# A change to a kernel

A Trainium2 kernel in raw Bass. Each change is traced through the code before it is run; then its result is given, and at the end why.

## The inputs

From the reference program:

~~~python
kernel_name = 'mk_gnn_ffn_d4_gnn_r32_be2b57'
~~~

The reference program's inputs, by name, type and shape:

~~~text
x: float32 [625, 768]
src: int32 [20000]
dst: int32 [20000]
L0_gnn_W1s: float32 [768, 768]
L0_gnn_b1s: float32 [768]
L0_gnn_W1d: float32 [768, 768]
L0_gnn_b1d: float32 [768]
L0_gnn_attn1: float32 [8, 96]
L0_gnn_ln1_w: float32 [768]
L0_gnn_ln1_b: float32 [768]
L0_gnn_Wos: float32 [768, 768]
L0_gnn_bos: float32 [768]
L0_gnn_Wod: float32 [768, 768]
L0_gnn_bod: float32 [768]
L0_gnn_attno: float32 [1, 768]
L0_gnn_lno_w: float32 [768]
L0_gnn_lno_b: float32 [768]
L0_ffn_router_w: float32 [768, 8]
L0_ffn_router_b: float32 [8]
L0_ffn_w1: float32 [8, 768, 3072]
L0_ffn_b1: float32 [8, 3072]
L0_ffn_w2: float32 [8, 3072, 768]
L0_ffn_b2: float32 [8, 768]
L1_gnn_W1: float32 [1024, 768]
L1_gnn_att_src1: float32 [8, 128]
L1_gnn_att_dst1: float32 [8, 128]
L1_gnn_b1: float32 [1024]
L1_gnn_W2: float32 [768, 1024]
L1_gnn_att_src2: float32 [1, 768]
L1_gnn_att_dst2: float32 [1, 768]
L1_gnn_b2: float32 [768]
L1_ffn_w_in: float32 [128, 768]
L1_ffn_g_in: float32 [768]
L1_ffn_w_out: float32 [768, 64]
L1_ffn_g_out: float32 [64]
L2_gnn_W: float32 [768, 768]
L2_gnn_b: float32 [768]
L2_ffn_gate_w: float32 [768, 6]
L2_ffn_gate_b: float32 [6]
L2_ffn_w1: float32 [6, 768, 96]
L2_ffn_b1: float32 [6, 96]
L2_ffn_w2: float32 [6, 96, 768]
L2_ffn_b2: float32 [6, 768]
L3_gnn_W1: float32 [768, 768]
L3_gnn_a_src1: float32 [4, 192]
L3_gnn_a_dst1: float32 [4, 192]
L3_gnn_b1: float32 [768]
L3_gnn_W2: float32 [768, 768]
L3_gnn_a_src2: float32 [4, 192]
L3_gnn_a_dst2: float32 [4, 192]
L3_gnn_b2: float32 [768]
L3_ffn_router_w: float32 [8, 768]
L3_ffn_router_b: float32 [8]
L3_ffn_expert_w: float32 [8, 768, 768]
L3_ffn_expert_b: float32 [8, 768]
~~~

## The kernel

This version passes the check below. Parts that the changes do not touch are left out, as marked.

~~~python
from contextlib import ExitStack
import numpy as np
import concourse.bass as bass
from concourse import mybir
F32 = mybir.dt.float32
BF16 = mybir.dt.bfloat16
F16 = mybir.dt.float16
F32R = mybir.dt.float32r
I32 = mybir.dt.int32
U32 = mybir.dt.uint32
ACT = mybir.ActivationFunctionType
ALU = mybir.AluOpType
AX_X = mybir.AxisListType.X
P = 128
SPLIT = 112
N = 625
R = 125
T = N // R
D = 768
KD = D // P
E = 20000
ET = -(-E // P)
EU = 12
SLOTS = 8
CH = 8
NQ = T * T
# ... lines 27 to 32 stand in the diff
FC = 2
NG = FF // (P * FC)
G1 = KD * FC * P + FC
G2 = FC * D
TU = 256
NU = 8 + (2 * N - 8) // TU
LOGITS0 = 16 * 2 * 9
SLOTS0 = 16 * (2 * NU + 1)
SU = TU // P
TURN = (6, 7, 0)
NP = (T - 1) * R + P
G3 = KD // 2 * D
HALF = 313
HALVES = ((0, HALF), (HALF, N))
NEGBIG = -1.0e30
TINY = 1.0e-16
LN_EPS = 1.0e-5
ROUND = 12582912.0
def count_segments():
    out = []
    for c in range(T):
        a, end = c * N, (c + 1) * N
        while a < end:
            b = min(end, (a // 512 + 1) * 512)
            out.append((c, a, b, a % 512 == 0))
            a = b
    return out
HEADS = [
    dict(h=8, c=96, kind="table"),
    dict(h=1, c=768, kind="table"),
    dict(h=8, c=128, kind="gat"),
    dict(h=1, c=768, kind="gat"),
    dict(h=1, c=768, kind="average"),
    dict(h=4, c=192, kind="gat"),
    dict(h=4, c=192, kind="gat"),
]
LINEARS = [
    (6, 768, 0), (6, 768, 0), (6, 768, 1), (6, 768, 1),
    (6, 1024, 3), (8, 768, 4), (6, 768, 6),
    (6, 768, 8), (6, 768, 9),
]
TR_CHUNKS = [6, 6, 6, 6, 8, 6, 6, 6, 6, 6, 6]
LINEARS_DONE = [2, 4, 5, 6, 7, 8, 9]
MB3 = 6 * T
ROOTS = 13
NOT_NORMS = (6, 7, 9)
def root_count(n, t):
    i = [k for k in range(ROOTS) if k not in NOT_NORMS].index(n)
    if n == 2:
        return T * i + 2 * t + 1
    if n == 3:
        return T * (i - 1) + 2 * t + 2
    return T * i + t + 1
def unit_place(n):
    if n == 0:
        return lambda s: (s % 8, s // 8)
    return lambda s: (s // T, s % T)
def units_before(n, kinds):
    return sum(T * s["h"] for s in HEADS[:n] if s["kind"] in kinds)
def build(nc, ins, out):
    ctx = ExitStack()
    with ctx:
        def sb(name, shape, dt=F32):
            return ctx.enter_context(nc.sbuf_tensor(name, shape, dt))
        def sem(name):
            return ctx.enter_context(nc.semaphore(name))
        def wait(eng, s, value):
            if isinstance(value, int) and value <= 0:
# ... lines 101 to 115 left out
        with ExitStack() as early:
            early.enter_context(nc.sbuf_tensor("unsplit", [P, 3584], F32))
            turned = early.enter_context(nc.sbuf_tensor("turned", [P, 3, 2 * P], F32R))
            early.enter_context(nc.sbuf_tensor("between", [P, 2 * 6144 - 2 * T * GW - 3584 - 6 * P], F32))
            large_rows = early.enter_context(nc.sbuf_tensor("large_rows", [P, 2, T, GW], F32R))
            small_rows = early.enter_context(nc.sbuf_tensor("small_rows", [P, 2, T, 1024], F32R))
        WB = sb("WB", [P, 2 * 6144])
        O = sb("O", [P, T, 1024])
        F = sb("F", [P, T, 1024])
        PB = sb("PB", [P, 3840])
# ... lines 126 to 129 left out
        NEG = sb("NEG", [P, T, N])
# ... lines 131 to 169 left out
        iotaU = sb("iotaU", [P, NU + 1])
        before = sb("before", [R, R])
        pick = sb("pick", [R, 3, T, 8])
        place_of = sb("place_of", [R, T, 8])
        slotf = sb("slotf", [R, 2, T])
        slots = sb("slots", [R, 2, T], I32)
        plan = sb("plan", [P, 5, 8])
        emptyf = sb("emptyf", [P, NU])
        paired = sb("paired", [P, NU])
        empty = sb("empty", [P, NU], I32)
        uexpf = sb("uexpf", [P, NU + 1])
        uexp = sb("uexp", [P, NU + 1], I32)
        nunits = sb("nunits", [P, 1], I32)
        b1c = sb("b1c", [P, 2, FC])
        Fz = F[:, :, :].rearrange("p t c -> p (t c)")
        Oz = O[:, :, :].rearrange("p t c -> p (t c)")
        XTz = XT[:, :, :].rearrange("p k n -> p (k n)")
        iota = XTz[:, 6 * N:7 * N]
        iota16 = XTz[:, 7 * N:7 * N + P // 2].bitcast(F16)
        earlier = XTz[:, 4688:4688 + P]
        given = idx[:, 0:2 * ET].rearrange("p (t k) -> p t k", k=2)
        blocks = idx[:, 0:2 * ES].rearrange("p (t k) -> p t k", k=2)
        Wz = W[:, :, :].rearrange("p a b -> p (a b)")
        PTz = PT[:, :, :, :].rearrange("p a b c -> p (a b c)")
        member = WB[:, 4608:4608 + (NQ * ET + 1) // 2].bitcast(BF16)[:, 0:NQ * ET].rearrange("p (b t) -> p b t", b=NQ)
        running = Fz[:, 3072:3072 + (NQ * ET + 1) // 2].bitcast(BF16)[:, 0:NQ * ET].rearrange("p (b t) -> p b t", b=NQ)
        spread = Oz[:, 0:NQ * ET].rearrange("p (b t) -> p b t", b=NQ)
        block_of = Fz[:, 2048:2048 + 2 * ET].rearrange("p (k t) -> p k t", k=2)
        bucket = Fz[:, 2370:2370 + ET]
        in_bucket, tiles_in, upto, until, lead, ends = [Fz[:, 2700 + 32 * k:2700 + 32 * k + NQ] for k in range(6)]
        tile_of, place_in, src1, dst1 = [F[:, k, GW:GW + ET] for k in range(4)]
        ohq = [(O if b < 15 else F)[:, b % 15 // 3 if b < 15 else 4, GW + 64 * (b % 3):GW + 64 * (b % 3) + 64].bitcast(F16)
               for b in range(NB)]
        ohv = [(Wz[:, D + EW * b:D + EW * (b + 1)] if b < 9 else PTz[:, EW * (b - 9):EW * (b - 8)] if b < 15
                else XTz[:, 4800:4800 + EW]).bitcast(F16) for b in range(NB)]
        block_at = Wz[:, D:D + 2 * ES].rearrange("p (k t) -> p k t", k=2)
        idT = Wz[:, 1300:1300 + 2 * P].bitcast(F16).rearrange("p (g n) -> p g n", g=2)
        oht = [O[:, k % 5, GW + 128 + 64 * (k // 5):GW + 192 + 64 * (k // 5)].bitcast(BF16) for k in (0, 1, 2, 3, 4)] \
            + [O[:, k, GW + 64 * j:GW + 64 * (j + 1)].bitcast(BF16) for k, j in ((2, 0), (2, 1), (3, 0))]
        ohs = [F[:, 1 + k % 4, GW + 64 * (k // 4):GW + 64 * (k // 4) + 64].bitcast(BF16) for k in range(8)]
        tgap = [O[:, k, GW:GW + P].bitcast(F16) for k in range(2)]
        tails = F[:, 0, GW + 152:GW + 152 + 8 * EU].rearrange("p (u h) -> p u h", u=EU)
        spread_ids = [WB[:, 1024 * b:1024 * (b + 1)].bitcast(F16) for b in range(2)]
        prod = [WB[:, 2048 + D * b:2048 + D * (b + 1)] for b in range(2)]
        ohT = [turned[0:R, b, :] for b in range(3)]
        large = [large_rows[0:R, 1 - side] for side in range(2)]
        little = [small_rows[0:R, 1 - side] for side in range(2)]
        ltile = WB[0:R, 0:10000].rearrange("p (u n h) -> p u n h", u=2, h=8)
        ltile1 = WB[0:R, 0:T * N].rearrange("p (t n) -> p t n", t=T)
        blank = NEG[:, :, :].rearrange("p t n -> p (t n)")[:, 0:D * 2]
        wlin = [WB[:, (0 if n % 2 else 7680) if n < 4 else 6144 * (n % 2):][:, 0:6144 if n >= 4 else 4608]
                for n in range(9)]
        TMP = W[:, :, :].rearrange("p a b -> p (a b)")[0:R, 0:1024]
        TMP2 = W[:, :, :].rearrange("p a b -> p (a b)")[0:R, 1024:2048]
        uw3 = [C[:, :, :].rearrange("p t n -> p (t n)")[:, 0:G3], NEG[:, :, :].rearrange("p t n -> p (t n)")[:, 0:G3]]
        hidT = WB[0:64, 3072:3072 + N].rearrange("p (t n) -> p t n", t=T)
        uout = Fz[:, 256:256 + SU * D].rearrange("p (s d) -> p s d", s=SU)
        urows = Fz[:, 256 + SU * D:256 + 2 * SU * D].rearrange("p (s d) -> p s d", s=SU)
        hid = Fz[:, 256 + 2 * SU * D:256 + 2 * SU * D + 2 * FC * TU].rearrange("p (u n) -> p u n", u=2)
        uw1 = [XN[:, :, :].rearrange("p t d -> p (t d)")[:, G1 * u:G1 * (u + 1)] for u in range(2)]
        uw2 = [PB[:, G2 * u:G2 * (u + 1)] for u in range(2)]
        ysmall = XTz[0:P // 2, 0:D].rearrange("p (h d) -> p h d", h=2)
        picked = [PB[:, 0:T * D].rearrange("p (t d) -> p t d", t=T), O[:, :, 0:D]]
        def mask(of=None):
            return (of or NEG)[0:R, :, :].rearrange("p t n -> p (t n)")
        def par(slot, width, w=None):
            return PB[0:R, slot * width:slot * width + (w or width)]
# ... lines 237 to 244 stand in the diff
        s_idx = sem("edges_loaded")
        s_rowt = sem("bucket_counts_ready")
        s_roff = sem("bucket_offsets_in_psum")
        s_place = sem("edge_places_ready")
        s_q = sem("place_onehots_ready")
        s_val = sem("tile_values_ready")
        s_pm = sem("edges_moved")
        s_sorted = sem("sorted_edges_ready")
        s_keys = sem("table_keys_ready")
        s_idt = sem("targets_turned")
        s_idc = sem("targets_copied")
        s_idw = sem("turned_targets_stored")
        s_idb = [sem(f"target_spread{b}_loaded") for b in range(2)]
        s_za = sem("first_columns_added")
        s_wa = sem("first_columns_weighed")
        s_tt = sem("turned_onehots_ready")
        s_zp = sem("target_rows_added")
        s_zero = sem("zeros_ready")
        s_low = sem("low_values_ready")
        s_zeroed = sem("logit_tables_zeroed")
        s_zslots = sem("slot_tables_zeroed")
        s_oh = sem("onehots_ready")
        s_odd = sem("odd_target_onehots_ready")
        s_ohu = sem("onehots_used")
        s_cnt = sem("counts_ready")
        s_link = sem("vector_link")
        s_mh = sem("minus_half_ready")
        s_var = sem("variances_ready")
        s_rstd = sem("rstds_ready")
        s_mom = sem("row_variances_ready")
        s_root = sem("row_rstds_ready")
        s_rows = sem("rows_ready")
        s_trp = sem("transposed_in_psum")
        s_trc = sem("transposed_copied")
        s_par = sem("params_loaded")
        s_pfree = sem("params_used")
        s_wl = [sem(f"linear_weights{u}") for u in range(2)]
        s_linp = sem("linear_in_psum")
        s_line = sem("linear_evacuated")
        s_frow = sem("table_rows_ready")
        s_gat = [sem(f"slot_outputs_gathered{t}") for t in range(T)]
        s_tc = sem("linear_parts_copied")
        s_zr = sem("last_columns_cleared")
        s_tg = sem("turned_gaps_ready")
        s_hi = sem("table_rows_rounded")
        s_lo = sem("table_rows_split")
        s_whole = sem("table_rows_whole")
        s_mul = sem("edge_products_ready")
        s_hd = sem("edge_head_sums_ready")
        s_lg = sem("edge_logits_ready")
        s_sc = [sem(f"edge_logits_scattered{k}") for k in range(SLOTS)]
        s_alt = [sem(f"second_edge_logits_scattered{k}") for k in range(SLOTS)]
        s_lt = [sem(f"logit_tile_loaded{u}") for u in range(2)]
        s_att = sem("attention_terms_ready")
        s_astp = sem("terms_transposed")
        s_ast = sem("terms_copied")
        s_bc = sem("source_terms_broadcast")
        s_many = sem("counts_above_zero_ready")
        s_ln = sem("logarithms_ready")
        s_v = sem("edge_terms_ready")
        s_lm = sem("masked_logits_ready")
        s_e = sem("exps_ready")
        s_p = sem("weights_ready")
        s_tp = sem("weights_transposed")
        s_pt = sem("weights_copied")
        s_op = sem("sums_in_psum")
        s_out = sem("sums_evacuated")
# ... lines 312 to 393 left out
        def _(sp):
# ... lines 395 to 397 left out
            def params(g):
                wait(sp, s_pfree, g)
                width, names = PARAMS[g]
                for k, name in enumerate(names):
                    n = ins[name].shape[1]
                    sp.dma_start(PB[:, k * width:k * width + n], ins[name].to_broadcast([P, n]))\
                      .then_inc(s_par, 16)
            def fill_tables():
                sp.wait_ge(s_zero, 1)
                zeros = NEG[:, :, :].rearrange("p t n -> p (t n)")
# ... lines 408 to 552 left out
        def _(pool):
# ... lines 554 to 599 left out
            pool.memset(NEG[:], 0.0).then_inc(s_zero, 1)
# ... lines 601 to 630 left out
            def units_from(u):
                with pool.If(units > u):
                    unit_store(u)
                    if u + 1 < NU:
                        units_from(u + 1)
            units_from(1)
            pool.wait_ge(s_left, 1)
            for t in range(T):
                for k in range(2):
                    pool.indirect_dma_start(
                        out=picked[k][0:R, t, :], out_offset=None, in_=slot_outs,
                        in_offset=bass.IndirectOffsetOnAxis(ap=slots[:, k, t:t + 1], axis=0)).then_inc(s_gat[t], 16)
            for n in range(4, ROOTS):
                rsqrt(n)
        @block.tensor
        def _(pe):
            def bucket_offsets():
                pe.wait_ge(s_rowt, 1)
                pe.wait_ge(s_trc, 2 * T)
                pe.matmul(PS[:, 0, 0:NQ], earlier, in_bucket, start=True, stop=True)
                pe.matmul(PS[:, 0, 32:32 + NQ], ones[:], in_bucket, start=True, stop=True).then_inc(s_roff, 1)
            def move_edges(a, b):
                pe.wait_ge(s_trc, 2 * T)
                for t in range(a, min(b, ET)):
                    pe.wait_ge(s_q, t + 1)
                    pe.wait_ge(s_val, t + 1)
                    pe.matmul(PS[:, 0, 0:2 * EW], ohq[t % NB], ohv[t % NB], start=t == 0, stop=t == ET - 1)\
                      .then_inc(s_pm, 1)
            def turn_targets():
                pe.wait_ge(s_sorted, 1)
                for k in range(2):
                    pe.transpose(PS[:, 1, k * P:(k + 1) * P], idf[:, 1 - k, 0:P], ident[:])
                    tr = pe.transpose(PS[0:ES - P, 1, (2 + k) * P:(3 + k) * P], idf[:, 1 - k, P:ES], ident[:])
                tr.then_inc(s_idt, 1)
            def blocks_of(q):
                n = min(4, ES - 4 * q)
                _, got = nc.values_load_multi_w_load_instructions(
                    idx[0:1, 8 * q:8 * q + 2 * n], engines=[mybir.EngineType.PE], min_val=0, max_val=T - 1,
                    skip_runtime_bounds_check_because="the sort gives blocks of real rows, and unfilled places block 0")
                return [(got[2 * k], got[2 * k + 1]) for k in range(n)]
            def node_rows(out, i, cd, cs, a, b, first=True):
                for side, c in ((0, cs), (1, cd)):
                    for part in (large, little):
                        mm = pe.matmul(out, ohT[i % 3][:, (1 - side) * P:(2 - side) * P],
                                       part[side][:, bass.ds(c, 1), a:b].rearrange("p o n -> p (o n)"),
                                       start=first, stop=side == 1 and part is little, skip_group_check=True)
                        first = False
                return mm
            def first_edges():
                pe.wait_ge(s_line, 2 * T * 2)
                pe.wait_ge(s_zero, 1)
                for bank in (2, 3, 4, 5, 6, 0, 1):
                    if bank == 0:
                        pe.wait_ge(s_sorted, 1)
                    if bank == 1:
                        pe.wait_ge(s_idc, 1)
                    pe.matmul(PS[:, bank, :], NEG[:, 0, 0:P], iota[:, 0:512], start=True, stop=False,
                                   skip_group_check=True)
                pe.wait_ge(s_lo, 2 * T)
                now, then = None, blocks_of(0)
                for i in range(ES):
                    if i % 4 == 0:
                        now = then
                    cs, cd = now[i % 4]
                    wait(pe, s_zr, i)
                    pe.wait_ge(s_oh, i + 1)
                    if i % 2:
                        pe.wait_ge(s_odd, i // 2 + 1)
# ... lines 699 to 709 stand in the diff
                pe.wait_ge(s_lo, 4 * T)
                now, then = None, blocks_of(0)
                for i in range(ES):
                    if i % 4 == 0:
                        now = then
                    cs, cd = now[i % 4]
                    pe.wait_ge(s_tt, ES + i + 1)
                    if i >= 4:
                        pe.wait_ge(s_hd, ES + i - 3)
                    node_rows(zw[i % 4][:, 0, 0:HB], i, cd, cs, 0, HB)
                    if i % 4 == 1 and i // 4 + 1 < EW // 4:
                        then = blocks_of(i // 4 + 1)
                    node_rows(zw[i % 4][:, 1, 0:GW - HB], i, cd, cs, HB, GW).then_inc(s_zp, 1)
            def transpose_rows(n, src):
                per = TR_CHUNKS[n] // 2
                for t in range(T):
                    pe.wait_ge(s_rows, T * n + t + 1)
                    for half in range(2):
                        g = 2 * T * n + 2 * t + half
                        wait(pe, s_trc, g - 3)
                        for k in range(per):
                            kk = half * per + k
                            tr = pe.transpose(PS[:, g % 4, k * R:(k + 1) * R],
                                              src[0:R, t, kk * P:(kk + 1) * P], ident[0:R, 0:R])
                        tr.then_inc(s_trp, 1)
            def linear(n, between=None):
                kc, width, m = LINEARS[n]
                w = wlin[n][:, 0:kc * width].rearrange("p (k c) -> p k c", k=kc)
                hw = width // 2
                pe.wait_ge(s_wl[n % 2], 16 * (n // 2 + 1))
                for t in range(T):
                    pe.wait_ge(s_trc, 2 * T * m + 2 * t + 2)
                    for half in range(2):
                        g = 2 * T * n + 2 * t + half
                        wait(pe, s_line, g - 3)
                        for k in range(kc):
                            mm = pe.matmul(PS[0:R, 4 + g % 4, 0:hw], XT[:, k, t * R:(t + 1) * R],
                                           w[:, k, half * hw:(half + 1) * hw], start=(k == 0), stop=(k == kc - 1))
                        mm.then_inc(s_linp, 1)
                    if between:
                        between(t)
            def attend(n):
                h, c, kind = HEADS[n]["h"], HEADS[n]["c"], HEADS[n]["kind"]
                soft = units_before(n, ("table", "gat"))
                gat = units_before(n, ("gat",))
                every = units_before(n, ("table", "gat", "average"))
                gats = sum(s["kind"] == "gat" for s in HEADS[:n])
                heads = sum(s["h"] for s in HEADS[:n] if s["kind"] == "gat")
                units = T * h
                place = unit_place(n)
                def broadcast(head):
                    wait(pe, s_v, gat + T * head)
                    for a, b in ((0, 512), (512, N)):
                        mm = pe.matmul(PSz[0:R, a:b], ident[0:h, head:head + 1].to_broadcast([h, R]),
                                       AT[0:h].rearrange("h t n -> h (t n)")[:, a:b], start=True, stop=True)
                    mm.then_inc(s_bc, 1)
                def turn(s):
                    t = place(s)[1]
                    if kind == "average":
                        src = C[0:R, t, :]
                    else:
                        pe.wait_ge(s_e, soft + s + 1)
                        src = W[0:R, s % 4, :]
                    wait(pe, s_pt, every + s - 1)
                    for b in range(T):
                        tr = pe.transpose(PSz[0:R, 1024 * (1 + s % 2) + b * P:1024 * (1 + s % 2) + b * P + R],
                                          src[:, b * R:(b + 1) * R], ident[0:R, 0:R])
                    tr.then_inc(s_tp, 1)
# ... lines 778 to 847 left out
            def mixture0():
# ... lines 849 to 860 left out
                def first(u, g, columns=TU):
# ... lines 862 to 900 left out
                def groups(u, columns):
                    for g in range(NG - 1):
                        first(u, g + 1, columns)
# ... lines 904 to 909 left out
                def unit(u):
# ... lines 911 to 918 left out
                    first(u + 1, 0)
# ... lines 920 to 923 left out
                first(0, 0)
# ... lines 925 to 1010 left out
            pe.wait_ge(s_mixd, T)
            mixture0()
            transpose_rows(3, XN)
            linear(4)
            attend(2)
            transpose_rows(4, O)
            linear(5)
            attend(3)
            bit_layer()
            transpose_rows(6, XN)
            linear(6)
            attend(4)
            transpose_rows(7, XN)
            route(1, 7)
            mix_bias(1)
            pe.wait_ge(s_mixd, 2 * T)
            mixture1()
            transpose_rows(8, XN)
            linear(7)
            attend(5)
            transpose_rows(9, O)
            linear(8)
            attend(6)
            transpose_rows(10, XN)
            route(2, 10)
            mix_bias(2)
            pe.wait_ge(s_mixd, 3 * T)
            mixture2()
        @block.scalar
        def _(act):
            def transpose_rows(n):
                per = TR_CHUNKS[n] // 2
                for t in range(T):
                    for half in range(2):
                        g = 2 * T * n + 2 * t + half
                        act.wait_ge(s_trp, g + 1)
                        act.copy(XT[:, half * per:(half + 1) * per, t * R:(t + 1) * R],
                                 PS[:, g % 4, 0:per * R].rearrange("p (k n) -> p k n", k=per)).then_inc(s_trc, 1)
            def round_table(g, side, tiles):
                for k, t in tiles:
                    act.wait_ge(s_frow, 2 * T * g + T * side + t + 1)
                    if k:
                        act.wait_ge(s_linp, 2 * T * (2 * g + k))
                    act.copy(large[side][:, t, :], (F, O)[side][0:R, t, 0:GW]).then_inc(s_hi, 1)
            def round_tables(g):
                round_table(g, 0, [(1, t) for t in range(T)])
                round_table(g, 1, [(0, t) for t in range(1, T)] + [(2, 0)])
            def turned_targets():
                act.wait_ge(s_idt, 1)
                act.copy(idT[:, 0, :], PS[:, 1, 0:2 * P])
                act.copy(idT[0:ES - P, 1, :], PS[0:ES - P, 1, 2 * P:4 * P]).then_inc(s_idc, 1)
            def edge_parts(g):
                chunks = -(-ES // CH)
                def turned_gap(i):
                    q = g * chunks + i // CH
                    if i % CH == 0:
                        act.wait_ge(s_idb[q % 2], 16 * (q // 2 + 1))
                    if i >= 2:
                        act.wait_ge(s_tt, ES * g + i - 1)
                    act.activation(tgap[i % 2][0:R], spread_ids[q % 2][0:R, i % CH * 2 * P:(i % CH + 1) * 2 * P],
                                   ACT.Abs, bias=node[0:R], scale=-1.0).then_inc(s_tg, 1)
                def turned_onehot(i):
                    act.wait_ge(s_tg, ES * g + i + 1)
                    wait(act, s_zp, ES * g + i - 2)
                    act.activation(ohT[i % 3], tgap[i % 2][0:R], ACT.Relu, bias=ones[0:R, 0:1],
                                   scale=-1.0).then_inc(s_tt, 1)
                turned_gap(0)
                turned_gap(1)
                turned_onehot(0)
                turned_onehot(1)
                for i in range(ES):
                    if g == 0:
                        act.wait_ge(s_za, i + 1)
                    else:
# ... lines 1085 to 1097 stand in the diff
                act.wait_ge(s_many, n + 1)
                act.activation(mask(), mask(), ACT.Ln).then_inc(s_ln, 1)
            def attend(n):
                h, kind = HEADS[n]["h"], HEADS[n]["kind"]
                soft = units_before(n, ("table", "gat"))
                every = units_before(n, ("table", "gat", "average"))
                gats = sum(s["kind"] == "gat" for s in HEADS[:n])
                heads = sum(s["h"] for s in HEADS[:n] if s["kind"] == "gat")
                units = T * h
                place = unit_place(n)
                if kind == "gat":
                    act.wait_ge(s_astp, gats + 1)
                    act.copy(AT[0:h], PSz[0:h, 0:T * P].rearrange("h (t n) -> h t n", t=T)[:, :, 0:R])\
                       .then_inc(s_ast, 1)
                for s in range(units + 2):
                    if kind == "gat" and s < units:
                        head, t = place(s)
                        act.wait_ge(s_bc, heads + head + 1)
                        wait(act, s_tp, every + s - 3)
                        act.activation(W[0:R, s % 4, :], PSz[0:R, 0:N], ACT.Identity, scale=-1.0,
                                       bias=a_d[:, t, head:head + 1]).then_inc(s_v, 1)
                    if kind != "average" and 1 <= s <= units:
                        v = s - 1
                        act.wait_ge(s_lm, soft + v + 1)
                        act.activation(W[0:R, v % 4, :], W[0:R, v % 4, :], ACT.Exp,
                                       bias=mn[:, v % 4:v % 4 + 1], scale=-1.0,
                                       accum_out=den[:, v % 4:v % 4 + 1]).then_inc(s_e, 1)
                    if s >= 2:
                        v = s - 2
                        act.wait_ge(s_tp, every + v + 1)
                        wait(act, s_op, every + v - 1)
                        act.copy(PT[0:R, v % 2],
                                 PSz[0:R, 1024 * (1 + v % 2):1024 * (1 + v % 2) + T * P]
                                 .rearrange("p (b n) -> p b n", b=T)[:, :, 0:R]).then_inc(s_pt, 1)
                    if n == 1 and s >= h + 3 and (s - 3) % h == 0:
                        elu_exp(n, (s - 3) // h - 1)
                for t in {0: range(T), 1: [T - 2, T - 1]}.get(n, []):
                    elu_exp(n, t)
            def elu_exp(g, t):
                act.wait_ge(s_neg, T * g + t + 1)
                act.activation(par(t % 2, D), par(t % 2, D), ACT.Exp).then_inc(s_elu, 1)
            def route(n):
                act.wait_ge(s_gap, n + 1)
                act.activation(gate[:, 1, :], gate[:, 0, :], ACT.Exp)
                e = N_EXP[n]
                for t in range(T):
                    a = act.activation(comb2[:, t, 0:e], LG[:, t, 0:e], ACT.Exp, bias=gate[:, 2, t:t + 1],
                                       accum_out=gate[:, 3, t:t + 1])
                a.then_inc(s_gex, 1)
            def mix_bias(n):
                act.wait_ge(s_mbt, n + 1)
                act.copy(AT[0:8], PSz[0:8, 0:T * P].rearrange("h (t n) -> h t n", t=T)[:, :, 0:R])\
                   .then_inc(s_mbc, 1)
            def mixture0():
                def round_rows(u):
                    for b in range(KD // 2):
                        act.wait_ge(s_ut, u * (KD // 2) + b + 1)
                        act.copy(urowsT2[:, 0, 2 * b * TU:2 * (b + 1) * TU], PS[:, TURN[b], 0:2 * TU]).then_inc(s_uc, 1)
                def round_first(u, g):
                    act.wait_ge(s_w1[g % 2], u * (16 * NG // 2) + 16 * (g // 2 + 1))
                    wait(act, s_ua, u * (NG * FC) + (g - 1) * FC)
                    act.copy(w1s[:, g % 2, 0, :], uw1[g % 2][:, 0:G1 - FC]).then_inc(s_hi1, 1)
                def round_second(u, g):
                    act.wait_ge(s_w2[g % 2], u * (16 * NG // 2) + 16 * (g // 2 + 1))
                    wait(act, s_ub, u * NG + g - 1)
                    act.copy(w2s[:, g % 2, 0, :], uw2[g % 2]).then_inc(s_hi2, 1)
                def small_part(u, g):
                    wait(act, s_hl, (u * NG + g - 1) * FC)
                    for c in range(FC):
# ... lines 1167 to 1175 left out
                def output_part(u):
                    act.wait_ge(s_ub, u * NG + NG)
                    wait(act, s_uy, u)
                    act.copy(ysmall, PS[P // 2:P, 4:6, 0:384]).then_inc(s_yb, 1)
                    wait(act, s_us, u * 16)
                    act.copy(uout[:, 0, :].rearrange("p (h d) -> p h d", h=2), PS[:, 2:4, 0:384]).then_inc(s_yb, 1)
# ... lines 1182 to 1221 left out
            def mixture2():
                def round_expert(e, u):
                    wait(act, s_mb, MB3 + (e - 1) * T)
                    for half in range(2):
                        act.wait_ge(s_m3w[half], e * 16 + 16)
                        act.copy(w3s[:, 2 * u + half, 0, :], uw3[half]).then_inc(s_h3, 1)
                act.wait_ge(s_sec, 7)
                act.wait_ge(s_trc, 2 * T * 11)
                act.copy(XT2[:, 0, :, 0:N], XT[:, 0:KD, :]).then_inc(s_xh, 1)
                for e in range(2):
                    for half in range(2):
                        act.wait_ge(s_m3w[half], e * 16 + 16)
                        act.copy(w3s[:, 2 * e + half, 0, :], uw3[half]).then_inc(s_h3, 1)
# ... lines 1235 to 1239 left out
            def bit_layer():
# ... lines 1241 to 1254 left out
                act.copy(hidT, PSz[0:64, 0:T * P].rearrange("h (t n) -> h t n", t=T)[:, :, 0:R]).then_inc(s_bqt, 1)
# ... lines 1256 to 1291 left out
        def _(dve):
# ... lines 1293 to 1400 left out
                link(dve.tensor_scalar(idf[:, 1, :], PS[:, 0, 0:ES], 1.0, None, ALU.subtract))
                link(dve.tensor_scalar(block_at, idf[:], -(R - 1) / 2.0, 1.0 / R, ALU.add, ALU.mult))
                link(dve.tensor_scalar(block_at, block_at, ROUND, None, ALU.add))
                link(dve.tensor_scalar(block_at, block_at, ROUND, 0.0, ALU.subtract, ALU.max))
                dve.tensor_scalar(pad, idf[:, 1, :], 0.0, no_edge[:, 0:1], ALU.is_lt, ALU.mult)
                link(dve.scalar_tensor_tensor(out=keyf, in0=idf[:, 1, :], scalar=float(N), in1=idf[:, 0, :],
                                              op0=ALU.mult, op1=ALU.add))
                dve.tensor_copy(blocks, block_at.rearrange("p k t -> p t k"))
                link(dve.scalar_tensor_tensor(out=spare, in0=idf[:, 1, :], scalar=0.0, in1=spare,
                                              op0=ALU.is_lt, op1=ALU.mult))
                link(dve.tensor_tensor(pad, pad, spare, ALU.add))
                dve.scalar_tensor_tensor(out=idf[:], in0=block_at, scalar=-float(R), in1=idf[:],
                                         op0=ALU.mult, op1=ALU.add).then_inc(s_sorted, 1)
                link(dve.tensor_tensor(keyf, keyf, pad, ALU.add))
                dve.tensor_copy(key[:], keyf).then_inc(s_keys, 1)
            def counts_out():
                dve.wait_ge(s_ohu, ES)
                dve.wait_ge(s_zeroed, LOGITS0)
                dve.wait_ge(s_zslots, SLOTS0)
                for c in range(T):
                    ins = dve.tensor_copy(C[0:R, c, :].rearrange("p (s n) -> p s n", s=T),
                                          tallied[0:R, c * T * P:(c + 1) * T * P]
                                          .rearrange("p (s n) -> p s n", s=T)[:, :, 0:R])
                ins.then_inc(s_cnt, 1)
                dve.wait_ge(s_cnt, 1)
            def mask_start():
                dve.tensor_scalar(mask(), mask(C), 1.0, None, ALU.max).then_inc(s_many, 1)
            def mask_end(n):
                off = (Oz if n else XTz)[0:R, 0:T * N]
                link(dve.tensor_scalar(off, mask(C), 0.5, -NEGBIG, ALU.is_lt, ALU.mult))
                dve.wait_ge(s_ln, n + 1)
                link(dve.tensor_tensor(mask(), off, mask(), ALU.subtract))
            def split_rows_of(g, side, t, order):
                dve.wait_ge(s_hi, 2 * T * g + order + 1)
                dve.tensor_tensor(little[side][:, t, 0:GW], (F, O)[side][0:R, t, 0:GW], large[side][:, t, :].bitcast(F32),
                                  ALU.subtract).then_inc(s_lo, 1)
            def edge_rows(n, g, side, between=None):
                buf = (F, O)[side]
                for t in range(T):
                    for half in range(2):
                        q = 2 * T * n + 2 * t + half
                        dve.wait_ge(s_linp, q + 1)
                        dve.tensor_tensor(buf[0:R, t, half * 384:(half + 1) * 384], PS[0:R, 4 + q % 4, 0:384],
                                          PB[0:R, side * D + half * 384:side * D + (half + 1) * 384], ALU.add)\
                           .then_inc(s_line, 1)
                    if g:
                        link(dve.memset(buf[0:R, t, D:GW], 0.0))
                    dve.wait_ge(s_line, q + 1)
                    link(dve.scalar_tensor_tensor(out=TMP[:, 0:D], in0=rows(t, buf), scalar=0.2,
                                                  in1=par(2, D), op0=ALU.mult, op1=ALU.mult))
                    h = HEADS[g]["h"]
                    dve.tensor_reduce(buf[0:R, t, D:D + h], TMP[:, 0:D].rearrange("p (h c) -> p h c", h=h),
                                      AX_X, ALU.add).then_inc(s_frow, 1)
                    if side:
                        split_rows_of(g, 0, t, t)
                        if t >= 2:
                            split_rows_of(g, 1, t - 1, T + t - 2)
                    if between:
                        between(t)
                if side:
                    split_rows_of(g, 1, T - 1, 2 * T - 2)
                    split_rows_of(g, 1, 0, 2 * T - 1)
            def whole_rows(g):
                dve.wait_ge(s_zp, ES * (g + 1))
                for t in range(T):
                    dve.tensor_tensor(rows(t, F), little[0][:, t, 0:D].bitcast(F32), large[0][:, t, 0:D].bitcast(F32),
                                      ALU.add).then_inc(s_whole, 1)
            def finish(g, i):
# ... lines 1469 to 1474 stand in the diff
                        dve.wait_ge((s_alt if g else s_sc)[last % SLOTS], 16 * (last // SLOTS + 1))
                dve.scalar_tensor_tensor(out=lgr[:, a:a + n, 0:h], in0=dots[:, a:a + n, 0:h], scalar=-0.8,
# ... lines 1477 to 1490 stand in the diff
                       .then_inc(s_hd, 1)
                def odd_targets(i):
                    wait(dve, s_ohu, i - 7)
                    dve.tensor_scalar(oht[i % 8], iota16, idf[:, 1, i:i + 1], None, ALU.is_equal).then_inc(s_odd, 1)
                for i in range(1, 6, 2):
                    odd_targets(i)
                for i in range(ES):
                    weigh_end(i)
                    if i:
                        head_sums(i - 1)
                    weigh_start(i)
                    if i % 2 and i + 6 < ES:
                        odd_targets(i + 6)
                    if i % 4 == 0 and i:
                        finish(0, i - 1)
                head_sums(ES - 1)
                finish(0, ES - 1)
                counts_out()
                whole_rows(0)
                mask_start()
                mask_end(0)
            def second_edges():
                def halves(ap):
                    return ap.rearrange("p (a c) -> p a c", a=2)
                def weigh(i):
                    dve.wait_ge(s_tc, ES + i + 1)
                    dve.wait_ge(s_hd, ES + i - 1)
                    dve.scalar_tensor_tensor(out=halves(prod[i % 2]), in0=zw[i % 4][:, :, 0:HB], scalar=0.0,
                                             in1=halves(PB[:, 2 * D:3 * D]), op0=ALU.max, op1=ALU.mult,
                                             accum_out=dots[:, i % EU, 0:1]).then_inc(s_hd, 1)
                for i in range(ES):
                    weigh(i)
                    if i % 4 == 0 and i:
                        finish(1, i - 1)
                finish(1, ES - 1)
                whole_rows(1)
            def attend(n, onto_x=False, settled=None):
                h, c, kind = HEADS[n]["h"], HEADS[n]["c"], HEADS[n]["kind"]
                soft = units_before(n, ("table", "gat"))
                gat = units_before(n, ("gat",))
                every = units_before(n, ("table", "gat", "average"))
                units = T * h
                place = unit_place(n)
                def front(s):
                    head, t = place(s)
                    r = s % 4
                    w = W[0:R, r, :]
                    if kind == "gat":
                        dve.wait_ge(s_v, gat + s + 1)
                        link(dve.scalar_tensor_tensor(out=w, in0=w, scalar=0.2, in1=w, op0=ALU.mult, op1=ALU.min))
                        src = w
                    else:
                        wait(dve, s_tp, every + s - 3)
                        if n == 0:
                            dve.wait_ge(s_lt[t % 2], 32 * (t // 2 + 1))
                            src = ltile[:, t % 2, :, head]
                        else:
                            dve.wait_ge(s_lt[1], 32 * 3)
                            src = ltile1[:, t, :]
                    dve.tensor_tensor_reduce(out=w, in0=src, in1=NEG[0:R, t, :], scale=1.0, scalar=-NEGBIG / 10,
                                             op0=ALU.add, op1=ALU.min, accum_out=mn[:, r:r + 1]).then_inc(s_lm, 1)
                def back(s):
                    r = s % 4
                    dve.wait_ge(s_e, soft + s + 1)
                    link(dve.tensor_scalar(rden[:, s % 8:s % 8 + 1], den[:, r:r + 1], TINY, None, ALU.add))
                    dve.reciprocal(rden[:, s % 8:s % 8 + 1], rden[:, s % 8:s % 8 + 1]).then_inc(s_p, 1)
                def evacuate(s):
                    head, t = place(s)
# ... lines 1559 to 1892 left out
            def bit_layer():
# ... lines 1894 to 1949 left out
                for t in range(T):
                    ins = dve.scalar_tensor_tensor(out=O[0:R, t, 64:128], in0=O[0:R, t, 0:64],
                                                   scalar=rstd[:, t:t + 1], in1=PB[0:R, D:D + 64],
# ... lines 1953 to 2125 left out
~~~

## The check

Each version is built for the chip and then run in the instruction-level simulator with its race detector on. The run must end, and the outputs must be finite and agree with the reference within bounds. A version can fail by a data race, a semaphore race, a deadlock, NaN or inf, wrong values, a read of memory that it has not written, or a refusal by the build. The simulator fills memory that was never written with NaN and refuses most reads of bytes that still belong to an earlier tile.

## Change 1, to the kernel above

~~~diff
--- before.py
+++ after.py
@@ -27,6 +27,7 @@
 ES = (E + NQ * (P - 1)) // P
 EW = -(-ES // 4) * 4
 HB = D // 2
+CUT = D + 8 - 384
 NB = 16
 GW = D + 8
 FF = 3072
@@ -237,8 +238,8 @@
         PS = ctx.enter_context(nc.psum_tensor("PS", [P, 8, 512], F32))
         PSz = PS[:, :, :].rearrange("p b n -> p (b n)")
         zw = [PS[:, 2 * b:2 * b + 2, :] for b in range(4)]
-        zA = PS[:, 6, P:P + GW - 512]
-        zB = PS[:, 7, 0:512]
+        zA = PS[:, 6, P:P + GW - CUT]
+        zB = PS[:, 7, 0:CUT]
         tallied = PSz[:, 0:NQ * P]
         s_const = sem("consts_loaded")
         s_x = sem("x_loaded")
@@ -699,11 +700,11 @@
                     pe.matmul(tallied[:, bass.ds((cd * T + cs) * P, P)], oht[i % 8], ohs[i % 8], start=False,
                               stop=i == ES - 1, skip_group_check=True).then_inc(s_ohu, 1)
                     pe.wait_ge(s_tt, i + 1)
-                    node_rows(zA, i, cd, cs, 512, GW, first=False).then_inc(s_za, 1)
+                    node_rows(zA, i, cd, cs, CUT, GW, first=False).then_inc(s_za, 1)
                     if i % 4 == 1 and i // 4 + 1 < EW // 4:
                         then = blocks_of(i // 4 + 1)
                     wait(pe, s_mul, i)
-                    node_rows(zB, i, cd, cs, 0, 512).then_inc(s_zp, 1)
+                    node_rows(zB, i, cd, cs, 0, CUT).then_inc(s_zp, 1)
                 pe.wait_ge(s_cnt, 1)
             def second_edges():
                 pe.wait_ge(s_line, 2 * T * 4)
@@ -1085,13 +1086,13 @@
                         act.wait_ge(s_zp, ES * g + i + 1)
                     if i >= EU:
                         act.wait_ge(s_lg, -(-ES // 4) * g + i // 4 - 2)
-                    tail = zA[:, D - 512:GW - 512] if g == 0 else zw[i % 4][:, 1, HB:GW - HB]
+                    tail = zA[:, D - CUT:GW - CUT] if g == 0 else zw[i % 4][:, 1, HB:GW - HB]
                     act.copy(tails[:, i % EU, :], tail).then_inc(s_tc, 1)
                     if i + 2 < ES:
                         turned_gap(i + 2)
                     if g == 0 and i + 1 < ES:
                         act.wait_ge(s_wa, i + 1)
-                        act.copy(zA, NEG[:, 0, 0:GW - 512]).then_inc(s_zr, 1)
+                        act.copy(zA, NEG[:, 0, 0:GW - CUT]).then_inc(s_zr, 1)
                     if i + 2 < ES:
                         turned_onehot(i + 2)
             def log_counts(n):
@@ -1469,6 +1470,7 @@
                 a, n = i // 4 * 4 % EU, i % 4 + 1
                 h = HEADS[g]["h"]
                 dve.wait_ge(s_hd, ES * g + i + 1)
+                dve.wait_ge(s_tc, ES * g + i + 1)
                 for k in range(n):
                     last = i // 4 * 4 + k - EU
                     if last >= 0:
@@ -1477,14 +1479,14 @@
                                          in1=tails[:, a:a + n, 0:h], op0=ALU.mult, op1=ALU.subtract).then_inc(s_lg, 1)
             def first_edges():
                 def weigh_end(i):
-                    dve.wait_ge(s_tc, i + 1)
+                    dve.wait_ge(s_za, i + 1)
                     wait(dve, s_hd, i - 1)
-                    dve.scalar_tensor_tensor(out=prod[i % 2][:, 512:D], in0=zA[:, 0:D - 512], scalar=0.0,
-                                             in1=PB[:, 2 * D + 512:3 * D], op0=ALU.max, op1=ALU.mult).then_inc(s_wa, 1)
+                    dve.scalar_tensor_tensor(out=prod[i % 2][:, CUT:D], in0=zA[:, 0:D - CUT], scalar=0.0,
+                                             in1=PB[:, 2 * D + CUT:3 * D], op0=ALU.max, op1=ALU.mult).then_inc(s_wa, 1)
                 def weigh_start(i):
                     dve.wait_ge(s_zp, i + 1)
-                    dve.scalar_tensor_tensor(out=prod[i % 2][:, 0:512], in0=zB, scalar=0.0,
-                                             in1=PB[:, 2 * D:2 * D + 512], op0=ALU.max, op1=ALU.mult).then_inc(s_mul, 1)
+                    dve.scalar_tensor_tensor(out=prod[i % 2][:, 0:CUT], in0=zB, scalar=0.0,
+                                             in1=PB[:, 2 * D:2 * D + CUT], op0=ALU.max, op1=ALU.mult).then_inc(s_mul, 1)
                 def head_sums(i):
                     dve.wait_ge(s_mul, i + 1)
                     dve.tensor_reduce(dots[:, i % EU, :], prod[i % 2].rearrange("p (h c) -> p h c", h=8), AX_X, ALU.add)\
~~~

### Trace

1. The hunks in order.
 - Hunk 1 adds `CUT = D + 8 - 384` = 392.
 - Hunk 2 makes `zA` PSUM bank 6, columns 128 to 512 (384 wide, was 264), and `zB` bank 7, columns 0 to 392 (was 512).
 - Hunk 3 moves the column split of the PE `node_rows` calls in `first_edges`.
 - Hunk 4 moves ACT's tail slice and its clearing copy of `zA`.
 - Hunk 5 adds `dve.wait_ge(s_tc, ES * g + i + 1)` to `finish`.
 - Hunk 6 makes `weigh_end` wait on `s_za` instead of `s_tc`, and recuts `prod`, `PB` and `zA`.

2. Do the shapes still agree? D = 768 and GW = 776.
 - `node_rows(zA, ..., CUT, GW)` gives columns 392 to 776, which is 384 wide, as `zA` is. `node_rows(zB, ..., 0, CUT)` is 392 wide on both sides.
 - The tail slice is `zA[:, 376:384]`, 8 columns, matching `tails[:, i % EU, :]`.
 - `weigh_end` writes `prod[:, 392:768]` (376) from `zA[:, 0:376]` and `PB[:, 1928:2304]` (376). `weigh_start` uses 392 in each operand.
 - `NEG[:, 0, 0:384]` lies inside N = 625.
 All shapes close.

3. Does the wider `zA` leave its bank or touch the tallies? `tallied = PSz[:, 0:NQ * P]` is 3200 columns. Banks 0 to 5 hold 3072, and bank 6 holds the last 128. `zA` begins at column 128 and ends at 512, so there is no overlap and no crossing.
 The opening matmul in bank 6, with `iota[:, 0:512]` and `start=True`, covers all 512 columns with zeros and sets their written bits. Columns 392 to 512 of the bank, newly part of `zA`, are therefore valid for `first=False` accumulation.
 Bank 7 gets `start=first` true on its first matmul, and only columns 0 to 392 are read. This closes.

4. Are the PE operands written before they are read? `large` is written over 0 to GW by `round_table`, and `little` over 0 to GW by `split_rows_of`. PE holds `pe.wait_ge(s_lo, 2 * T)` first. The recut reads the same 776 columns, divided elsewhere.

5. Does the moved `s_tc` wait leave `tails` protected? The reader is `finish(0, i - 1)`, for example at i = 4: it handles tiles 0 to 3 and waits for `s_tc >= 4`, so tails 0 to 3 are present. The last call `finish(0, ES - 1)` waits for `s_tc >= ES`. For g = 1 the wait is `ES + i + 1`, which `weigh` has already met.
 Reuse of a slot: ACT at i = 12 waits for `s_lg >= 1`, the first finish. That finish is issued after `weigh_start(4)` and needs only `s_tc >= 4`, so it does not depend on tile 12. No cycle closes here.

6. Is there a deadlock through the new wait? For tile i: PE increments `s_za`; DVE's `weigh_end(i)` and ACT's tail copy both become ready; DVE increments `s_wa`; ACT clears and increments `s_zr`. PE goes to tile i + 1 on `wait(pe, s_zr, i)` with its loop index. The zB matmul waits for `s_mul` i, coming from `weigh_start(i - 1)`. Each increment comes from an earlier step, so nothing waits on itself.

7. What did the old `s_tc` wait in `weigh_end` order? Before, the chain was PE `s_za`, then ACT tail copy, `s_tc`, then DVE read of `zA`, `s_wa`, then ACT clear. Take i = 0 after the change.
 - ACT: `act.wait_ge(s_za, i + 1)`, then `act.copy(tails[:, 0, :], tail)`, reading bank 6, columns 504 to 512.
 - DVE: `dve.wait_ge(s_za, 1)`, then `scalar_tensor_tensor` with `in0=zA[:, 0:376]`, reading bank 6, columns 128 to 504.
 Both start from the same increment, and neither waits for the other. The columns are disjoint, but the bank and the partitions are the same.
 The Trainium skill's PSUM page states that two different engines on one bank and quadrant at once raise `PSUM_COLLISION`, ScalarE read against VectorE read included and disjoint columns included; colliding readers mostly get wrong data. Its rule is to guard by bank and quadrant, not by address.

8. Could something else separate those two reads? `weigh_end(i)` also has `wait(dve, s_hd, i - 1)`, which concerns `head_sums(i - 2)` and is met early. At i = 0 it is no wait. At a middle tile such as i = 20, ACT additionally waits for `s_lg >= 20 // 4 - 2 = 3`, which may delay it but is no order against DVE. At i = ES - 1 the two again share only `s_za >= ES`. The only later meeting is `finish`, after both reads. The suspicion is not closed: the pair is unordered on every tile.

9. Does ACT's clear still come after its own tail read? The tail copy reads `zA[:, 376:384]`; then `turned_gap(i + 2)`; then `act.wait_ge(s_wa, i + 1)`; then `act.copy(zA, NEG[:, 0, 0:384])` overwrites those columns. Formerly `s_wa` implied `s_tc`, so the read had completed. Now `s_wa` i + 1 implies only `s_za` and DVE's read, so a completion edge is gone.
 The Trainium skill says ScalarE's queue is strict FIFO, which gives start order. The kernel itself waits for completion before such same-engine overwrites: `turned_gap` holds `act.wait_ge(s_tt, ES * g + i - 1)` before it reuses `tgap[i % 2]`, and `weigh_end` holds `s_hd` before it reuses `prod[i % 2]`. Whether a detector objects here is not settled by the printed lines, but this is a second lost edge in the same place.

10. Are PE's writes to bank 6 still ordered? PE at tile i + 1 waits for `s_zr >= i + 1`, and the clear follows DVE's read through `s_wa` and ACT's tail read in queue order. The tally matmul that may land in bank 6 sits behind the same wait. `counts_out` reads bank 6 after `finish(0, ES - 1)`, hence after `s_tc >= ES`. Those pairs close.

11. Weighing: shapes, sums, tails and progress hold. The riskiest new access is DVE's read of bank 6 beside ACT's tail read of the same bank, from the first tile on, with the overwrite of step 9 second. No printed wait orders the pair. The forecast is a PSUM bank conflict reported as a race. The remaining doubt is whether the simulator treats two reads of one bank as a conflict.

Verdict before the run: it fails with a data race (chance of passing: 27 in 100).

### Result

The version failed with a data race.

~~~text
PsumBankConflict: PSUM bank conflict (core 0): Activation READ(PS) and the earlier DVE READ(PS) both use PSUM bank 6, partitions 0-31, and nothing orders them: the earlier instruction is DVE instruction #489 and engine Activation is only synchronized with DVE instructions through #483.
Prior Instruction I-65585 : DVE TensorScalarPtr wait:S[first_columns_added]>=1 out=[dt.float32@WB_set+2440:[[12288, 128], [1, 376]]] in=[dt.float32@PS_set+3200:[[4096, 128], [1, 376]], 0, dt.float32@PB_set+1928:[[3840, 128], [1, 376]]] op0=AluOpType.max reverse0=False op1=AluOpType.mult reverse1=False apply_transpose=False is_tensor_scalar_addr=False is_scalar_tensor_tensor=True is_tensor_tensor_scan=False negate_second_output=False  update:S[first_columns_weighed]++1
Current Instruction I-57915 : ACT TensorCopy wait:S[first_columns_added]>=1 out=[dt.float32@F_set+928:[[5120, 128], [1, 8]]] in=[dt.float32@PS_set+3576:[[4096, 128], [1, 8]]]  update:S[linear_parts_copied]++1
~~~

## Trying a fix

Step 7 found this: DVE #489 is `weigh_end`'s 376-column read, Activation's is the 8-column tail copy, both on bank 6 behind only `s_za`. A repair can order the reads; letting ACT wait for `s_wa` keeps DVE's early start. Step 9's lost edge needs `s_tc` before the clear.

~~~diff
--- before.py
+++ after.py
@@ -1087,4 +1087,6 @@
                     if i >= EU:
                         act.wait_ge(s_lg, -(-ES // 4) * g + i // 4 - 2)
+                    if g == 0:
+                        act.wait_ge(s_wa, i + 1)
                     tail = zA[:, D - CUT:GW - CUT] if g == 0 else zw[i % 4][:, 1, HB:GW - HB]
                     act.copy(tails[:, i % EU, :], tail).then_inc(s_tc, 1)
@@ -1092,5 +1094,5 @@
                         turned_gap(i + 2)
                     if g == 0 and i + 1 < ES:
-                        act.wait_ge(s_wa, i + 1)
+                        act.wait_ge(s_tc, i + 1)
                         act.copy(zA, NEG[:, 0, 0:GW - CUT]).then_inc(s_zr, 1)
                     if i + 2 < ES:
~~~

Each tile now runs PE `s_za`, DVE read, `s_wa`, ACT tail read, `s_tc`, ACT clear, `s_zr`, so bank 6 has one user at a time. `weigh_end(i)` needs no tail of its tile, and `finish(0, i - 1)` asks only for tails whose `s_wa` came earlier, so no cycle appears. The last tile also gives `s_wa` its full count. The remaining risk is a hidden conflict in left-out lines or another effect of the new cut, which seems small. Chance of passing: 88 in 100.

The patched version passed the check.

The run confirms the `s_wa` order; the `s_tc` wait before the clear was not tested alone, and the patched version was not run on a chip. The patch cures the fault and keeps the new cut and DVE's wait on `s_za`. It gives up ACT's overlap with DVE's read: `turned_gap(i + 2)`, behind the tail copy, now also follows `s_wa`. The forecast's "Each tile now runs" is false for tile ES - 1, which has no clear and no `s_zr`.

## Why change 1 failed

Before change 1, `weigh_end` had `dve.wait_ge(s_tc, i + 1)`, so DVE read bank 6 only after ACT's tail copy had completed. The deciding rule is on the Trainium skill's PSUM page: two engines on one bank and quadrant at once collide, even when both only read and their columns are disjoint. By that page a chip is harmed too when the reads overlap: error 1004, and colliding readers mostly get wrong data, less of it for smaller footprints. This kernel on a chip: not run.

The trace in hindsight. The forecast was right. Step 7 decided it.

Step 5, "needs only `s_tc >= 4`", is false: `finish(0, 3)` also waits for `s_hd` >= 4. `head_sums(3)` gives that at tile 4, so tile 12 is still not needed.

Step 8, "The only later meeting is `finish`", holds for tile ES - 1, which has no clear, but is false for the tiles before it: there ACT's `act.wait_ge(s_wa, i + 1)` before the clear comes sooner, though still after the tail read.

The doubt in step 11, whether two reads count as a conflict, is settled: they do. The second lost edge, in step 9, was not reported; the patched version does not have it, because the clear waits for `s_tc`.

To carry over. When a wait on one reader's semaphore is replaced by a wait on the producer's, check whether the two readers, on different engines, share a PSUM bank and quadrant with nothing else to order them: disjoint columns and read-only access do not make them safe. Check as well what the removed wait implied for later overwrites.
